# A change to a kernel

A Trainium2 kernel in Tile. Each change is traced through the code before it is run; then its result is given, and at the end why.

## The inputs

From the reference program:

~~~python
kernel_name = 'mk_seq_postln_d1_jaxref_r8_7f11da'
def setup_inputs(seed: int=0):
    np.random.seed(seed)
    _w = jnp.asarray
    def _L0_attn_setup():
        import jax, jax.numpy as jnp
        import numpy as np
        B, S, E, H = (2, 256, 256, 16)
        D = E // H
        NEG = -1e+30
        def alibi_slopes(n_heads):
            return jnp.asarray(2.0 ** (-8.0 * np.arange(1, n_heads + 1) / n_heads), dtype=jnp.float32)
        key = jax.random.key(seed)
        ks = jax.random.split(key, 5)
        sc = 0.02
        return {'x': jax.random.normal(ks[0], (B, S, E), dtype=jnp.float32), 'Wq': jax.random.normal(ks[1], (E, E), dtype=jnp.float32) * sc, 'Wk': jax.random.normal(ks[2], (E, E), dtype=jnp.float32) * sc, 'Wv': jax.random.normal(ks[3], (E, E), dtype=jnp.float32) * sc, 'Wo': jax.random.normal(ks[4], (E, E), dtype=jnp.float32) * sc, 'bo': jnp.zeros((E,), dtype=jnp.float32)}
    _L0_attn_in = _L0_attn_setup()
    def _L0_ffn_setup():
        import jax, jax.numpy as jnp
        import numpy as np
        H = 256
        E = 64
        I = 64
        SI = 64
        TOP_K = 8
        B, T = (2, 64)
        key = jax.random.key(seed)
        ks = jax.random.split(key, 8)
        s = 0.02
        return {'h': jax.random.normal(ks[0], (B, T, H), jnp.float32), 'gate_w': jax.random.normal(ks[1], (E, H), jnp.float32) * s, 'gu_w': jax.random.normal(ks[2], (E, 2 * I, H), jnp.float32) * s, 'dp_w': jax.random.normal(ks[3], (E, H, I), jnp.float32) * s, 'sh_gate_w': jax.random.normal(ks[4], (SI, H), jnp.float32) * s, 'sh_up_w': jax.random.normal(ks[5], (SI, H), jnp.float32) * s, 'sh_down_w': jax.random.normal(ks[6], (H, SI), jnp.float32) * s, 'sh_gate1_w': jax.random.normal(ks[7], (1, H), jnp.float32) * s}
    _L0_ffn_in = _L0_ffn_setup()
    _d = {'L0_attn_x': _L0_attn_in['x'], 'L0_attn_Wq': _L0_attn_in['Wq'], 'L0_attn_Wk': _L0_attn_in['Wk'], 'L0_attn_Wv': _L0_attn_in['Wv'], 'L0_attn_Wo': _L0_attn_in['Wo'], 'L0_attn_bo': _L0_attn_in['bo'], 'L0_ffn_gate_w': _L0_ffn_in['gate_w'], 'L0_ffn_gu_w': _L0_ffn_in['gu_w'], 'L0_ffn_dp_w': _L0_ffn_in['dp_w'], 'L0_ffn_sh_gate_w': _L0_ffn_in['sh_gate_w'], 'L0_ffn_sh_up_w': _L0_ffn_in['sh_up_w'], 'L0_ffn_sh_down_w': _L0_ffn_in['sh_down_w'], 'L0_ffn_sh_gate1_w': _L0_ffn_in['sh_gate1_w']}
    _x0 = _d['L0_attn_x']
    _d['L0_attn_x'] = jax.random.normal(jax.random.fold_in(jax.random.key(seed), 1), (4, 512, 256), dtype=_x0.dtype)
    del _x0
    return _d
~~~

## The kernel

This version passes the check below. Parts that the changes do not touch are left out, as marked.

~~~python
from contextlib import ExitStack
import concourse.bass as bass
import concourse.tile as tile
from concourse import mybir
from concourse.masks import make_identity
from concourse._compat import with_exitstack
FP = mybir.dt.float32
I32 = mybir.dt.int32
BF = mybir.dt.bfloat16
AF = mybir.ActivationFunctionType
ALU = mybir.AluOpType
AX = mybir.AxisListType
P = 128
HEADS, HD = 16, 16
TOP = 8
NEG = -1.0e30
BIG = 3.0e38
EPS = 1.0e-5
LIMIT = 1.0e30
AFTER = mybir.DependencyInfo(mybir.DependencyClass.Sync, mybir.DependencyReason.DATA)
SLOTS = 112
QUAD = 4
MOVE = 4
LAG = 2
def slope(h):
    return 2.0 ** (-8.0 * (h + 1) / HEADS)
@with_exitstack
def general_path(
    ctx: ExitStack,
    tc: tile.TileContext,
    x, wq, wk, wv, wo, bo, qscale, gate, gu, dp, shgu, shdp, out,
):
    nc = tc.nc
    B, S, E = x.shape
    NT = S // P
    KC = E // P
    NE = gate.shape[2] - 1
    NP = NE // 2
    GUC = 4
    DPC = 8
    const = ctx.enter_context(tc.tile_pool(name="g_const", bufs=1))
    wpool = ctx.enter_context(tc.tile_pool(name="g_wpool", bufs=1))
    xpool = ctx.enter_context(tc.tile_pool(name="g_xpool", bufs=3))
    apool = ctx.enter_context(tc.tile_pool(name="g_apool", bufs=1))
    tpool = ctx.enter_context(tc.tile_pool(name="g_tpool", bufs=2))
    ppool = ctx.enter_context(tc.tile_pool(name="g_ppool", bufs=2))
    small = ctx.enter_context(tc.tile_pool(name="g_small", bufs=4))
    mpool = ctx.enter_context(tc.tile_pool(name="g_mpool", bufs=3))
    dram = ctx.enter_context(tc.tile_pool(name="g_dram", bufs=2, space=bass.MemoryType.DRAM))
    ps_s = ctx.enter_context(tc.tile_pool(name="g_ps_s", bufs=2, space=bass.MemoryType.PSUM))
    ps_a = ctx.enter_context(tc.tile_pool(name="g_ps_a", bufs=2, space=bass.MemoryType.PSUM))
    ps_m = ctx.enter_context(tc.tile_pool(name="g_ps_m", bufs=1, space=bass.MemoryType.PSUM))
    xs = {}
    def load_x(b):
        xs[b] = xpool.tile([P, NT, E], FP, tag="x", name=f"x_{b}")
        nc.sync.dma_start(out=xs[b], in_=x[b].rearrange("(t p) e -> p t e", p=P))
    load_x(0)
    w_sb = {}
    for name, src in (("q", wq), ("k", wk), ("v", wv), ("o", wo)):
        w_sb[name] = wpool.tile([P, KC, E], FP, tag=f"w{name}", name=f"w{name}_sb")
        nc.sync.dma_start(out=w_sb[name], in_=src.rearrange("(c p) n -> p c n", p=P))
    qs = const.tile([P, 4], FP, name="qs")
    nc.sync.dma_start(out=qs, in_=qscale)
    bo_b = const.tile([P, E], FP, name="bo_b")
    nc.sync.dma_start(out=bo_b, in_=bo.to_broadcast([P, E]))
    gate_sb = wpool.tile([P, KC, NE + 1], FP, name="gate_sb")
    nc.sync.dma_start(out=gate_sb, in_=gate)
    gu_sb, dp_sb = [], []
    for c in range(NP // GUC):
        g_t = wpool.tile([P, GUC, KC, 2, P], FP, tag=f"gu{c}", name=f"gu_sb{c}")
        nc.sync.dma_start(out=g_t, in_=gu[:, c * GUC : (c + 1) * GUC])
        gu_sb.append(g_t)
        if c % (DPC // GUC) == 0:
            d = c * GUC // DPC
            d_t = wpool.tile([P, DPC, E], FP, tag=f"dp{d}", name=f"dp_sb{d}")
            nc.sync.dma_start(out=d_t, in_=dp[:, d * DPC : (d + 1) * DPC])
            dp_sb.append(d_t)
    shgu_sb = wpool.tile([P, KC, 2, 64], FP, name="shgu_sb")
    nc.sync.dma_start(out=shgu_sb, in_=shgu)
    shdp_sb = wpool.tile([64, E], FP, name="shdp_sb")
    nc.sync.dma_start(out=shdp_sb, in_=shdp)
    ident = const.tile([P, P], FP, name="ident")
    make_identity(nc, ident)
    dist = const.tile([P, S], FP, name="dist")
# ... lines 85 to 92 left out
    mhalf = const.tile([P, NT], FP, name="mhalf")
    nc.gpsimd.memset(mhalf, -0.5)
    def transpose_in(src, b, what):
        dst = tpool.tile([P, KC, S], FP, tag=what, name=f"{what}_{b}", bufs=2 if what == "x1T" else 1)
        for c in range(KC):
            pt = ps_a.tile([P, S], FP, tag="a", name=f"pt_{what}_{b}_{c}")
            for t in range(NT):
                nc.tensor.transpose(pt[:, t * P : (t + 1) * P], src[:, t, c * P : (c + 1) * P], ident)
            nc.scalar.copy(dst[:, c, :], pt)
        return dst
    def layernorm(r, b, n):
        st = small.tile([P, NT, 6], FP, tag="st", name=f"st{n}_{b}")
        mv = small.tile([P, NT, 2], FP, tag="mv", name=f"mv{n}_{b}")
        for t in range(NT):
            nc.vector.bn_stats(out=st[:, t, :], in_=r[:, t, :])
            nc.vector.bn_aggr(out=mv[:, t, :], in_=st[:, t, :])
        ve = small.tile([P, NT], FP, tag="ve", name=f"ve{n}_{b}")
        nc.vector.tensor_scalar(ve, mv[:, :, 1], EPS, None, ALU.add)
        rstd = small.tile([P, NT], FP, tag="rstd", name=f"rstd{n}_{b}")
        nc.gpsimd.tensor_tensor(rstd, ve, mhalf, ALU.pow)
        for t in range(NT):
            nc.vector.tensor_scalar(
                r[:, t, :], r[:, t, :], mv[:, t, 0:1], rstd[:, t : t + 1], ALU.subtract, ALU.mult
            )
    routed = {}
    def attention(b):
        xb = xs[b]
        if b + 1 < B:
            load_x(b + 1)
        xT = transpose_in(xb, b, "xT")
        yield
        qT = apool.tile([P, KC, 2, S], FP, tag="qT", name=f"qT_{b}")
        kT = apool.tile([P, KC, S], FP, tag="kT", name=f"kT_{b}")
        for c in range(KC):
            pq = ps_a.tile([P, S], FP, tag="a", name=f"pq_{b}_{c}")
# ... lines 128 to 136 left out
            pk = ps_a.tile([P, S], FP, tag="a", name=f"pk_{b}_{c}")
# ... lines 138 to 144 left out
        va = apool.tile([P, NT, HEADS, HD + 1], FP, tag="va", name=f"va_{b}")
        nc.gpsimd.memset(va[:, :, :, HD : HD + 1], 1.0)
        for t2 in range(0, NT, 2):
            pv = ps_a.tile([P, 2, E], FP, tag="a", name=f"pv_{b}_{t2}")
# ... lines 149 to 160 left out
        cx = apool.tile([P, NT, E], FP, tag="cx", name=f"cx_{b}")
        def scores(c, par, rr, t):
            w = (t + 1) * P
            pr = ppool.tile([P, 2, S], FP, tag="pr", name=f"pr_{b}_{c}_{par}_{rr}_{t}", bufs=3)
            nm = small.tile([P, 2], FP, tag="nm", name=f"nm_{b}_{c}_{par}_{rr}_{t}")
            sc = []
            for j in range(2):
                r0 = 32 * (rr + j)
                s_ps = ps_s.tile([P, S], FP, tag="s", name=f"s_{b}_{c}_{par}_{rr}_{t}_{j}")
# ... lines 170 to 185 left out
        def context(c, par, rr, t, pr):
            w = (t + 1) * P
            prT = ppool.tile([P, 2, S], FP, tag="prT", name=f"prT_{b}_{c}_{par}_{rr}_{t}")
            for j in range(2):
                pt = ps_a.tile([P, S], FP, tag="a", name=f"pt_{b}_{c}_{par}_{rr}_{t}_{j}")
                for kb in range(t + 1):
                    nc.tensor.transpose(
                        pt[:, kb * P : (kb + 1) * P], pr[:, j, kb * P : (kb + 1) * P], ident
                    )
                nc.scalar.copy(prT[:, j, :w], pt[:, :w])
            av = ps_a.tile([P, 2, HD + 1], FP, tag="a", name=f"av_{b}_{c}_{par}_{rr}_{t}")
            for j in range(2):
                h = 8 * c + 2 * (rr + j) + par
                for kb in range(t + 1):
                    nc.tensor.matmul(
                        av[:, j, :], prT[:, j, kb * P : (kb + 1) * P], va[:, kb, h, :],
                        start=(kb == 0), stop=(kb == t),
                    )
            rs = small.tile([P, 2, 1], FP, tag="rs", name=f"rs_{b}_{c}_{par}_{rr}_{t}")
            nc.vector.reciprocal(rs, av[:, :, HD : HD + 1])
            heads = cx[:, t, :].rearrange("p (c r q d) -> p c q r d", c=KC, r=4, q=2, d=HD)
            nc.vector.tensor_tensor(
                heads[:, c, par, rr : rr + 2, :], av[:, :, 0:HD], rs.to_broadcast([P, 2, HD]), ALU.mult
            )
        before = None
# ... lines 211 to 222 left out
        for t2 in range(0, NT, 2):
            po = ps_a.tile([P, 2, E], FP, tag="a", name=f"po_{b}_{t2}")
# ... lines 225 to 232 left out
        x1T = transpose_in(xb, b, "x1T")
        yield
        pl = ps_a.tile([P, NT, NE + 1], FP, tag="a", name=f"pl_{b}")
# ... lines 236 to 241 left out
        lg = apool.tile([P, NT, NE + 1], FP, tag="lg", name=f"lg_{b}")
        nc.vector.tensor_copy(lg, pl)
        m8 = small.tile([P, NT, TOP], FP, tag="m8", name=f"m8_{b}")
        rest = apool.tile([P, NT, NE], FP, tag="rest", name=f"rest_{b}")
        nmx = small.tile([P, NT], FP, tag="nmx", name=f"nmx_{b}")
        wt = apool.tile([P, NT, NE + 1], FP, tag="wt", name=f"wt_{b}")
# ... lines 248 to 258 left out
        sm = small.tile([P, NT], FP, tag="sm", name=f"sm_{b}")
# ... lines 260 to 268 left out
        pw = ps_a.tile([P, S], FP, tag="a", name=f"pw_{b}")
        for t in range(NT):
            nc.tensor.transpose(pw[: NE + 1, t * P : (t + 1) * P], wt[:, t, :], ident)
        wT = apool.tile([NE + 1, S], FP, tag="wT", name=f"wT_{b}")
        nc.scalar.copy(wT, pw[: NE + 1, :])
        wd = dram.tile([NE + 1, S], FP, tag="wd", name=f"wd_{b}")
# ... lines 275 to 277 left out
    def moe(b):
        x1, x1T, wd = routed.pop(b)
        acc = [ps_m.tile([P, 2, E], FP, tag=f"acc{i}", name=f"acc_{b}_{i}") for i in range(NT // 2)]
        def broadcast(p):
            wb = mpool.tile([P, S], FP, tag="wb", name=f"wb_{b}_{p}", bufs=4)
            for e in range(2 if p < NP else 1):
                nc.sync.dma_start(
                    out=wb[64 * e : 64 * e + 64, :],
                    in_=wd[2 * p + e : 2 * p + e + 1, :].to_broadcast([64, S]),
                )
            return wb
        def up(p, wb):
            m = P if p < NP else 64
            gp = ps_m.tile([P, S], FP, tag="g", name=f"g_{b}_{p}")
            uq = ps_m.tile([P, S], FP, tag="u", name=f"u_{b}_{p}")
# ... lines 293 to 296 left out
            a = mpool.tile([P, S], FP, tag="ma", name=f"ma_{b}_{p}")
            v = mpool.tile([P, S], FP, tag="mv", name=f"mvu_{b}_{p}", bufs=2)
# ... lines 299 to 302 left out
            return a
        def down(p, a):
            m = P if p < NP else 64
            w = dp_sb[p // DPC][:, p % DPC, :] if p < NP else shdp_sb
            for t in range(NT):
                nc.tensor.matmul(
                    acc[t // 2][:, t % 2, :], a[:m, t * P : (t + 1) * P], w,
                    start=(p == 0 and t % 2 == 0), stop=(p == NP), skip_group_check=True,
                )
# ... lines 312 to 326 left out
    for _ in attention(0):
# ... lines 328 to 331 left out
        for p, _ in enumerate(moe(b)):
            while n < (p + 1) * 40 // 31 and next(beside, beside) is not beside:
                n += 1
        for _ in beside:
# ... lines 336 to 353 left out
):
    nc = tc.nc
    fast = ctx.enter_context(ExitStack())
    B, S, E = x.shape
    NT = S // P
    KC = E // P
    NE = gate.shape[2] - 1
    NP = NE // 2
    GUC = 4
    NQ = NE // QUAD
    ROWS = SLOTS * NE
    const = fast.enter_context(tc.tile_pool(name="const", bufs=1))
    wpool = fast.enter_context(tc.tile_pool(name="wpool", bufs=1))
    xpool = fast.enter_context(tc.tile_pool(name="xpool", bufs=1))
    apool = fast.enter_context(tc.tile_pool(name="apool", bufs=1))
    tpool = fast.enter_context(tc.tile_pool(name="tpool", bufs=1))
    ppool = fast.enter_context(tc.tile_pool(name="ppool", bufs=1))
    small = fast.enter_context(tc.tile_pool(name="small", bufs=3))
    mpool = fast.enter_context(tc.tile_pool(name="mpool", bufs=2))
    dram = fast.enter_context(tc.tile_pool(name="dram", bufs=1, space=bass.MemoryType.DRAM))
    ps_a = fast.enter_context(tc.tile_pool(name="ps_a", bufs=2, space=bass.MemoryType.PSUM))
    ps_m = fast.enter_context(tc.tile_pool(name="ps_m", bufs=1, space=bass.MemoryType.PSUM))
    xs = {}
    def load_x(b):
        xs[b] = xpool.tile([P, NT, E], FP, tag=f"x{b}", name=f"x_{b}")
        nc.sync.dma_start(out=xs[b], in_=x[b].rearrange("(t p) e -> p t e", p=P))
    load_x(0)
    w_sb = {}
    def load_w(name, src):
        w_sb[name] = wpool.tile([P, KC, E], FP, tag=f"w{name}", name=f"w{name}_sb")
        nc.sync.dma_start(out=w_sb[name], in_=src.rearrange("(c p) n -> p c n", p=P))
    load_w("q", wq)
    load_w("k", wk)
    qs = const.tile([P, 4], FP, name="qs")
    nc.sync.dma_start(out=qs, in_=qscale)
    load_w("v", wv)
    bo_b = const.tile([P, E], FP, name="bo_b")
    nc.sync.dma_start(out=bo_b, in_=bo.to_broadcast([P, E]))
    load_x(1)
    load_w("o", wo)
    gate_sb = wpool.tile([P, KC, NE + 1], FP, name="gate_sb")
    nc.sync.dma_start(out=gate_sb, in_=gate)
    shgu_sb = wpool.tile([P, KC, 2, 64], FP, name="shgu_sb")
    nc.sync.dma_start(out=shgu_sb, in_=shgu)
    shdp_sb = wpool.tile([64, E], FP, name="shdp_sb")
    nc.sync.dma_start(out=shdp_sb, in_=shdp)
    rows_in = [dram.tile([ROWS, E], FP, name=f"rows_in{i}") for i in range(3)]
    rows_out = [dram.tile([ROWS, E], FP, name=f"rows_out{i}") for i in range(B)]
    zero = mpool.tile([SLOTS, QUAD, E], FP, tag="xq", name="zero", bufs=3)
    nc.vector.memset(zero, 0.0)
    def clear(i):
        for q in range(NQ):
            nc.sync.dma_start(
                out=rows_in[i].rearrange("(s e) h -> s e h", e=NE)[:, q * QUAD : (q + 1) * QUAD, :], in_=zero
            )
# ... lines 409 to 411 left out
    for c in range(NP // GUC):
        g_t = wpool.tile([P, GUC, KC, 2, P], FP, tag=f"gu{c}", name=f"gu_sb{c}")
# ... lines 414 to 418 left out
    ident = const.tile([P, P], FP, name="ident")
    make_identity(nc, ident)
    own = const.tile([P, 2], FP, name="own")
    nc.vector.tensor_scalar(own, qs[:, 0:2], 0.0, None, ALU.not_equal)
    pos = const.tile([P, NT], FP, name="pos")
# ... lines 424 to 427 left out
    decay = const.tile([P, NT, HEADS], FP, name="decay")
# ... lines 429 to 431 left out
    least = const.tile([P, NT, HEADS], FP, name="least")
    nc.vector.tensor_scalar(least, decay, 1.0, None, ALU.max)
    keep = const.tile([P, P], FP, name="keep")
# ... lines 435 to 438 left out
    fine = const.tile([P, NT, 4, 1], FP, name="fine")
    nc.gpsimd.memset(fine, 1.0)
    fits = const.tile([P, NT], FP, name="fits")
    nc.gpsimd.memset(fits, 1.0)
    ones = const.tile([P, P], BF, name="ones")
    nc.gpsimd.memset(ones, 1.0)
    before = const.tile([P, P], BF, name="before")
# ... lines 446 to 448 left out
    number = const.tile([P, NE], FP, name="number")
# ... lines 450 to 452 left out
    va = const.tile([P, NT, HEADS, 2 * HD], FP, name="va")
    nc.gpsimd.memset(va, 0.0)
    nc.vector.tensor_copy(va[:, :, :, HD], decay)
    def transpose_in(src, b, what, pool, tag):
        dst = pool.tile([P, KC, S], FP, tag=tag, name=f"{what}_{b}")
        pt = ps_a.tile([P, KC, S], FP, tag="a", name=f"pt_{what}_{b}")
        for c in range(KC):
            for t in range(NT):
                nc.tensor.transpose(pt[:, c, t * P : (t + 1) * P], src[:, t, c * P : (c + 1) * P], ident)
        nc.scalar.copy(dst[:, 0, :], pt[:, 0, :])
        nc.vector.tensor_copy(dst[:, 1, :], pt[:, 1, :])
        return dst
    def layernorm(r, name):
        n = r.shape[1]
        st = small.tile([P, n, 6], FP, tag=f"st{n}", name=f"st_{name}")
        mv = small.tile([P, n, 2], FP, tag=f"mv{n}", name=f"mv_{name}")
        for t in range(n):
            nc.vector.bn_stats(out=st[:, t, :], in_=r[:, t, :])
        for t in range(n):
            nc.vector.bn_aggr(out=mv[:, t, :], in_=st[:, t, :])
        ve = small.tile([P, n], FP, tag=f"ve{n}", name=f"ve_{name}")
        nc.vector.tensor_scalar(ve, mv[:, :, 1], EPS, None, ALU.add)
        rstd = small.tile([P, n], FP, tag=f"rstd{n}", name=f"rstd_{name}")
        step = small.tile([P, n], FP, tag=f"step{n}", name=f"step_{name}")
        nc.vector.tensor_scalar(rstd.bitcast(I32), ve.bitcast(I32), 1, None, ALU.arith_shift_right)
        nc.vector.tensor_scalar(
            rstd.bitcast(I32), rstd.bitcast(I32), -1.0, float(0x5F3759DF), ALU.mult, ALU.add
        )
        for _ in range(3):
            nc.vector.scalar_tensor_tensor(step, rstd, -0.5, rstd, ALU.mult, ALU.mult)
            nc.vector.tensor_tensor(step, step, ve, ALU.mult)
            nc.vector.scalar_tensor_tensor(rstd, step, 1.5, rstd, ALU.add, ALU.mult)
        for t in range(n):
            nc.vector.tensor_scalar(
                r[:, t, :], r[:, t, :], mv[:, t, 0:1], rstd[:, t : t + 1], ALU.subtract, ALU.mult
            )
    def attention(b, alone):
        xb = xs[b]
        xT = transpose_in(xb, b, "xT", tpool, "xT")
        yield
        qT = apool.tile([P, KC, 2, S], FP, tag="qT", name=f"qT_{b}")
        kT = apool.tile([P, KC, S], FP, tag="kT", name=f"kT_{b}")
        for c in range(KC):
            ps = ps_a.tile([P, 2, S], FP, tag="a", name=f"pqk_{b}_{c}")
            for i, n in enumerate("qk"):
                for kc in range(KC):
                    nc.tensor.matmul(
                        ps[:, i, :], w_sb[n][:, kc, c * P : (c + 1) * P], xT[:, kc, :],
                        start=(kc == 0), stop=(kc == KC - 1),
                    )
# ... lines 503 to 506 left out
        pv = ps_a.tile([P, NT, HEADS, HD], FP, tag="a", name=f"pv_{b}")
        for t in range(NT):
            for kc in range(KC):
                nc.tensor.matmul(
                    pv[:, t], xT[:, kc, t * P : (t + 1) * P], w_sb["v"][:, kc, :],
                    start=(kc == 0), stop=(kc == KC - 1),
                )
        for t in range(NT):
            nc.vector.tensor_tensor(
                va[:, t, :, 0:HD], pv[:, t], decay[:, t, :, None].to_broadcast([P, HEADS, HD]), ALU.mult
            )
        nc.gpsimd.tensor_tensor(xb, xb, bo_b[:, None, :].to_broadcast([P, NT, E]), ALU.add)
        yield
        cx = tpool.tile([P, NT, E], FP, tag="xT", name=f"cx_{b}")
        probs = {}
        def exps(c, par, kb):
            w = S - kb * P
            pr = ppool.tile([P, 4, w], FP, tag=f"pr{kb}", name=f"pr_{b}_{c}_{par}_{kb}")
            probs[c, par, kb] = pr
            for r2 in range(0, 4, 2):
                s_ps = ps_a.tile([P, 2, S], FP, tag="a", name=f"sT_{b}_{c}_{par}_{kb}_{r2}")
                for r in range(2):
                    rows = slice(32 * (r2 + r), 32 * (r2 + r) + 32)
                    nc.tensor.matmul(
                        s_ps[:, r, :w], kT[rows, c, kb * P : (kb + 1) * P], qT[rows, c, par, kb * P :],
                        start=True, stop=True,
                    )
                nc.scalar.activation(pr[:, r2 : r2 + 2, :], s_ps[:, :, :w], AF.Exp, scale=1.0 / HD**0.5)
            nc.vector.tensor_tensor(
                pr[:, :, 0:P], pr[:, :, 0:P], keep[:, None, :].to_broadcast([P, 4, P]), ALU.mult
            )
        def context(c, par, kb, av):
            pr = probs.pop((c, par, kb))
            for r in range(4):
                nc.tensor.matmul(
                    av[32 * r : 32 * r + 32, kb * P :], va[:, kb, 8 * c + 2 * r + par, :], pr[:, r, :],
                    start=(kb == 0), stop=(kb == NT - 1), skip_group_check=True,
                )
        def normalize(c, par, avs, pt):
            for t in range(NT):
                nc.tensor.transpose(pt[:, t * P : (t + 1) * P], avs[:, t * P : (t + 1) * P], ident)
            pt = pt.rearrange("p (t r d) -> p t r d", t=NT, r=4)
            rs = small.tile([P, NT, 4, 1], FP, tag="rs", name=f"rs_{b}_{c}_{par}")
            rel = small.tile([P, NT, 4, 1], FP, tag="rel", name=f"rel_{b}_{c}_{par}")
            nc.vector.reciprocal(rs, pt[:, :, :, HD : HD + 1])
            heads = cx.rearrange("p t (c r q d) -> p c q t r d", c=KC, r=4, q=2, d=HD)
            nc.vector.tensor_tensor(
                heads[:, c, par], pt[:, :, :, 0:HD], rs.to_broadcast([P, NT, 4, HD]), ALU.mult
            )
            bound = least.rearrange("p t (c r q) -> p c q t r", c=KC, r=4, q=2)
# ... lines 557 to 559 left out
        def sums(c, par, ps):
            avs = ppool.tile([P, S], FP, tag="avs", name=f"avs_{b}_{c}_{par}")
            nc.scalar.copy(avs, ps)
            return avs
        groups = [(c, par) for c in range(KC) for par in range(2)]
        old = ready = None
        for m, new in enumerate(groups + [None]):
            if m < alone or m == alone == len(groups):
                av = ps_m.tile([P, S], FP, tag="gu", name=f"av_{b}_{m}") if old else None
                for kb in range(NT):
                    if old:
                        context(*old, kb, av)
                    if new:
                        exps(*new, kb)
                    if kb == 0 and ready:
                        normalize(*ready, ps_m.tile([P, S], FP, tag="x", name=f"pt_c_{b}_{m}"))
                        ready = None
                    if new:
                        yield
                if old:
                    ready = (*old, sums(*old, av))
                if not new:
                    yield
            else:
                if old:
                    av = ps_a.tile([P, 2, S], FP, tag="a", name=f"av_{b}_{m}")[:, 0, :]
                    for kb in range(NT):
                        context(*old, kb, av)
                    if ready:
                        normalize(*ready, ps_a.tile([P, 2, S], FP, tag="a", name=f"pt_c_{b}_{m}")[:, 1, :])
                    ready = (*old, sums(*old, av))
                    yield
                if new:
                    exps(*new, 0)
                    yield
                if ready and new:
                    normalize(*ready, ps_a.tile([P, 2, S], FP, tag="a", name=f"pt_d_{b}_{m}")[:, 0, :])
# ... lines 597 to 603 left out
        normalize(*ready, ps_a.tile([P, 2, S], FP, tag="a", name=f"pt_c_{b}")[:, 0, :])
# ... lines 605 to 607 left out
        po = ps_a.tile([P, NT, E], FP, tag="a", name=f"po_{b}")
        for t in range(NT):
            for kc in range(KC):
                nc.tensor.matmul(
                    po[:, t, :], cxT[:, kc, t * P : (t + 1) * P], w_sb["o"][:, kc, :],
                    start=(kc == 0), stop=(kc == KC - 1),
                )
            if t % 2:
                nc.vector.tensor_tensor(xb[:, t - 1 : t + 1, :], po[:, t - 1 : t + 1, :], xb[:, t - 1 : t + 1, :], ALU.add)
        yield
    routed = {}
    def route(b):
        xb = xs[b]
        for t in range(0, NT, 2):
            layernorm(xb[:, t : t + 2, :], f"1_{b}_{t}")
            yield
        x1T = transpose_in(xb, b, "x1T", tpool, "x1T")
        yield
        pl = ps_a.tile([P, NT, NE + 1], FP, tag="a", name=f"pl_{b}")
        for t in range(NT):
            for kc in range(KC):
                nc.tensor.matmul(
                    pl[:, t, :], x1T[:, kc, t * P : (t + 1) * P], gate_sb[:, kc, :],
                    start=(kc == 0), stop=(kc == KC - 1),
                )
        lg = apool.tile([P, NT, NE + 1], FP, tag="lg", name=f"lg_{b}")
        nc.vector.tensor_copy(lg, pl)
        yield
        m8 = small.tile([P, NT, TOP], FP, tag="m8", name=f"m8_{b}")
        rest = apool.tile([P, NT, NE], FP, tag="rest", name=f"rest_{b}")
        for t in range(NT):
            nc.vector.max(out=m8[:, t, :], in_=lg[:, t, 0:NE])
            nc.vector.match_replace(
                out=rest[:, t, :], in_to_replace=m8[:, t, :], in_values=lg[:, t, 0:NE], imm_value=-BIG
            )
        chosen = apool.tile([P, NT, NE], BF, tag="chosen", name=f"chosen_{b}")
        nc.vector.tensor_tensor(chosen, rest, lg[:, :, 0:NE], ALU.not_equal)
        yield
        slot = ps_a.tile([P, NT, NE], FP, tag="a", name=f"slot_{b}")
        nc.tensor.matmul(slot, before, chosen, start=True, stop=False, skip_group_check=True)
        for t in range(NT - 1):
            nc.tensor.matmul(
                slot[:, t + 1 :, :], ones, chosen[:, t : t + 1, :].to_broadcast([P, NT - 1 - t, NE]),
                start=False, stop=(t == NT - 2), skip_group_check=True,
            )
        row = apool.tile([P, NT, NE], FP, tag="row", name=f"row_{b}")
        nc.vector.scalar_tensor_tensor(
            row, slot, float(NE), number[:, None, :].to_broadcast([P, NT, NE]), ALU.mult, ALU.add
        )
        nc.vector.tensor_tensor(row, row, chosen, ALU.mult)
        r8 = small.tile([P, NT, TOP], FP, tag="r8", name=f"r8_{b}", bufs=4)
        for t in range(NT):
            nc.vector.max(out=r8[:, t, :], in_=row[:, t, :])
        nc.vector.scalar_tensor_tensor(fits, r8[:, :, 0], ROWS + 0.5, fits, ALU.is_le, ALU.mult)
        routed[b] = [row, rest, r8]
        yield
        sig = small.tile([P, NT, 1], FP, tag="sig", name=f"sig_{b}", bufs=4)
        nc.scalar.activation(sig, lg[:, :, NE : NE + 1], AF.Tanh, scale=0.5)
        nc.vector.tensor_scalar(sig, sig, 0.25, 0.25, ALU.mult, ALU.add)
        half = ps_a.tile([64, 2, S], FP, tag="a", name=f"sh_{b}")
        for which in range(2):
            for kc in range(KC):
                nc.tensor.matmul(
                    half[:, which, :], shgu_sb[:, kc, which, :], x1T[:, kc, :], start=(kc == 0), stop=(kc == KC - 1)
                )
        sa = apool.tile([64, S], FP, tag="sa", name=f"sa_{b}", bufs=3)
        nc.scalar.activation(sa, half[:, 0, :], AF.Tanh, scale=0.5)
        nc.vector.scalar_tensor_tensor(sa, sa, 1.0, half[:, 0, :], ALU.add, ALU.mult)
        nc.vector.tensor_tensor(sa, half[:, 1, :], sa, ALU.mult)
        nmx = small.tile([P, NT], FP, tag="nmx", name=f"nmx_{b}")
        nc.vector.tensor_scalar(nmx, m8[:, :, 0], -1.0, None, ALU.mult)
        for t in range(NT):
            nc.scalar.activation(
                rest[:, t, :], lg[:, t, 0:NE], AF.Exp, bias=nmx[:, t : t + 1], scale=1.0
            )
        routed[b] += [sa, sig]
        yield
    weighted = {}
    def weights(b):
        row, rest, r8 = routed[b][0:3]
        w8 = small.tile([P, NT, TOP], FP, tag="w8", name=f"w8_{b}", bufs=4)
        weighted[b] = w8
        for t in range(NT):
            pick = apool.tile([P, TOP, NE], FP, tag="pick", name=f"pick_{b}_{t}")
            for k in range(TOP):
                nc.vector.scalar_tensor_tensor(
                    pick[:, k, :], row[:, t, :], r8[:, t, k : k + 1], rest[:, t, :], ALU.is_equal, ALU.mult
                )
            nc.vector.tensor_reduce(w8[:, t, :], pick, AX.X, ALU.add)
            yield
        sm = small.tile([P, NT, 1], FP, tag="sm", name=f"sm_{b}")
        nc.vector.tensor_reduce(sm, w8, AX.X, ALU.add)
        nc.vector.reciprocal(sm, sm)
        nc.vector.scalar_tensor_tensor(w8, w8, 0.5, sm.to_broadcast([P, NT, TOP]), ALU.mult, ALU.mult)
        yield
    moves = [(t, k) for t in range(NT) for k in range(0, TOP, MOVE)]
    def rows_of(b, t, k, what, last):
        at = small.tile([P, MOVE], I32, tag="at", name=f"at_{what}_{b}_{t}_{k}", bufs=6)
        nc.vector.tensor_scalar(at, routed[b][2][:, t, k : k + MOVE], 1.0, last, ALU.subtract, ALU.min)
        return at
    scattered = {}
# ... lines 709 to 721 left out
    def experts(alone):
        steps = [(b, q) for b in range(B) for q in range(NQ)]
        def load(n):
            b, q = steps[n]
            xq = mpool.tile([SLOTS, QUAD, E], FP, tag="xq", name=f"xq_{b}_{q}", bufs=3)
            src = rows_in[b % 3].rearrange("(s e) h -> s e h", e=NE)
            i = nc.sync.dma_start(out=xq, in_=src[:, q * QUAD : (q + 1) * QUAD, :]).ins
            for m in scattered[b]:
                tc.add_manual_dep(i, m.name, AFTER)
            return xq
        def load_down(n):
            b, q = steps[n]
            dq = mpool.tile([P, QUAD // 2, E], FP, tag="dq", name=f"dq_{b}_{q}", bufs=3)
            nc.sync.dma_start(out=dq, in_=dp[:, 2 * q : 2 * q + 2, :])
            return dq
        def transposes(n, j, xq):
            b, q = steps[n]
            if b >= alone and j:
                ps = ps_a.tile([P, 2, S], FP, tag="a", name=f"px_{b}_{q}_{j}")[:, 0, 0 : 4 * SLOTS]
            else:
                ps = ps_m.tile([P, 4 * SLOTS], FP, tag="x", name=f"px_{b}_{q}_{j}")
            ps = ps.rearrange("p (e c s) -> p e c s", e=2, c=KC)
            for e in range(2):
                for c in range(KC):
                    nc.tensor.transpose(
                        ps[:, e, c, :], xq[:, 2 * j + e, c * P : (c + 1) * P], ident[:SLOTS, :SLOTS]
                    )
            xt = mpool.tile([P, 2, KC, SLOTS], FP, tag=f"xt{j}", name=f"xt_{b}_{q}_{j}")
            if j == 0:
                nc.scalar.copy(xt, ps)
            else:
                nc.vector.tensor_copy(xt, ps)
            return xt
        def up(n, j, xt, gu_ps):
            p = 2 * steps[n][1] + j
            for which in range(2):
                for kc in range(KC):
                    for e in range(2):
                        nc.tensor.matmul(
                            gu_ps[64 * e : 64 * e + 64, j, which, :],
                            gu_sb[p // GUC][:, p % GUC, kc, which, 64 * e : 64 * e + 64], xt[:, e, kc, :],
                            start=(kc == 0), stop=(kc == KC - 1), skip_group_check=True,
                        )
        def gated(n, gu_ps):
            a = mpool.tile([P, 2, SLOTS], FP, tag="ma", name="ma_{}_{}".format(*steps[n]))
            nc.scalar.activation(a, gu_ps[:, :, 0, :], AF.Tanh, scale=0.5)
            nc.vector.scalar_tensor_tensor(a, a, 1.0, gu_ps[:, :, 0, :], ALU.add, ALU.mult)
            nc.vector.tensor_tensor(a, gu_ps[:, :, 1, :], a, ALU.mult)
            return a
        def down(n, a, dq):
            b, q = steps[n]
            ys = ps_m.tile([SLOTS, 2, 2, E], FP, tag="y", name=f"y_{b}_{q}")
            for j in range(2):
                for e in range(2):
                    nc.tensor.matmul(
                        ys[:, e, j, :], a[64 * e : 64 * e + 64, j, :], dq[64 * e : 64 * e + 64, j, :],
                        start=True, stop=True,
                    )
            yq = mpool.tile([SLOTS, 2, 2, E], FP, tag="yq", name=f"yq_{b}_{q}")
            nc.scalar.copy(yq.rearrange("s j e h -> s e j h"), ys)
            dst = rows_out[b].rearrange("(s e) h -> s e h", e=NE)
            nc.scalar.dma_start(
                out=dst[:, q * QUAD : (q + 1) * QUAD, :], in_=yq.rearrange("s j e h -> s (j e) h")
            )
        def shared(b):
            sa, sig = routed[b][3:5]
            sd = ps_a.tile([P, NT, E], FP, tag="a", name=f"sd_{b}")
            for t in range(NT):
                nc.tensor.matmul(sd[:, t, :], sa[:, t * P : (t + 1) * P], shdp_sb, start=True, stop=True)
            for t in range(NT):
                nc.vector.scalar_tensor_tensor(
                    xs[b][:, t, :], sd[:, t, :], sig[:, t, :], xs[b][:, t, :], ALU.mult, ALU.add
                )
        rows = {n: load(n) for n in range(3)}
        wd = {n: load_down(n) for n in range(2)}
        yield
        xts = [transposes(0, j, rows[0]) for j in range(2)]
        late = None
        for n, (b, q) in enumerate(steps):
            if n + 3 < len(steps):
                rows[n + 3] = load(n + 3)
            if b >= alone and q % 2:
                gu_ps = ps_a.tile([P, 2, S], FP, tag="a", name=f"gu_{b}_{q}")[:, 0, 0 : 4 * SLOTS]
            else:
                gu_ps = ps_m.tile([P, 4 * SLOTS], FP, tag="gu", name=f"gu_{b}_{q}")
            gu_ps = gu_ps.rearrange("p (j w s) -> p j w s", j=2, w=2)
            nxt = []
            for j in range(2):
                up(n, j, xts[j], gu_ps)
                if j == 1:
                    a = gated(n, gu_ps)
                if n + 1 < len(steps):
                    nxt.append(transposes(n + 1, j, rows[n + 1]))
                if j == 1:
                    if late is not None:
                        down(*late)
                    late = (n, a, wd.pop(n))
                    if n + 2 < len(steps):
                        wd[n + 2] = load_down(n + 2)
                yield
            xts = nxt
            rows.pop(n)
            if q == 2:
                shared(b)
                yield
        down(*late)
        yield
    def combine(b):
        acc, w8 = xs[b], weighted.pop(b)
        got = {}
        for n in range(len(moves) + LAG):
            if n < len(moves):
                t, k = moves[n]
                at = rows_of(b, t, k, "out", ROWS - 1.0)
                g = mpool.tile([P, MOVE, E], FP, tag="got", name=f"got_{b}_{t}_{k}", bufs=LAG + 1)
                for j in range(MOVE):
                    nc.gpsimd.indirect_dma_start(
                        out=g[:, j, :], out_offset=None, in_=rows_out[b],
                        in_offset=bass.IndirectOffsetOnAxis(ap=at[:, j : j + 1], axis=0),
                        bounds_check=ROWS - 1, oob_is_err=False,
                    )
                got[n] = g
            if n >= LAG:
                t, k = moves[n - LAG]
                g = got.pop(n - LAG)
                for j in range(MOVE):
                    nc.vector.scalar_tensor_tensor(
                        acc[:, t, :], g[:, j, :], w8[:, t, k + j : k + j + 1], acc[:, t, :], ALU.mult, ALU.add
                    )
                if t % 2 and k + MOVE == TOP:
                    yield
                    part = slice(t - 1, t + 1)
                    layernorm(acc[:, part, :], f"2_{b}_{t}")
                    nc.sync.dma_start(
                        out=out[b].rearrange("(t p) e -> p t e", p=P)[:, part, :], in_=acc[:, part, :]
                    )
            yield
    def out_of_range():
        row = const.tile([P, 1], FP, name="row")
        nc.vector.tensor_reduce(row, fine, AX.XYZ, ALU.min)
        nc.vector.tensor_reduce(fits[:, 0:1], fits, AX.X, ALU.min)
        good = const.tile([P, 1], BF, name="good")
        nc.vector.tensor_tensor(good, row, fits[:, 0:1], ALU.mult)
        count = ps_a.tile([P, 2, S], FP, tag="a", name="count")[:, 0, :]
        nc.tensor.matmul(count[0:1, 0:1], good, ones[:, 0:1], start=True, stop=True)
        flag = const.tile([1, 1], mybir.dt.int32, name="flag")
        nc.vector.tensor_scalar(flag, count[0:1, 0:1], P - 0.5, None, ALU.is_lt)
        return nc.values_load(flag, min_val=0, max_val=1)
    def weave(*parts):
        steps = []
        for m, (n, lo, hi, g) in enumerate(parts):
            steps += [(lo + (i + 0.5) / n * (hi - lo), m, g) for i in range(n)]
        for _, _, g in sorted(steps, key=lambda s: s[:2]):
            next(g, None)
        for *_, g in parts:
            for _ in g:
                pass
    attn = [attention(b, n) for b, n in enumerate((NT, NT, 2, 0))]
    find, weigh, send, back = ([f(b) for b in range(B)] for f in (route, weights, dispatch, combine))
    work = experts(2)
    def check_range():
        nonlocal again
        again = out_of_range()
        yield
    again = None
    A, R, W, D, F, C = 24, 7, 5, 8, 33, 12
    with tc.manual_schedule():
        weave(
            (A, 0, 60, attn[0]),
            (A, 60, 120, attn[1]), (R, 60, 84, find[0]), (D, 90, 135, send[0]), (W, 92, 120, weigh[0]),
            (12, 120, 148, attn[2]), (R, 121, 145, find[1]), (D, 150, 195, send[1]), (W, 150, 190, weigh[1]),
            (16, 148, 240, attn[2]), (R, 240, 262, find[2]), (D, 268, 313, send[2]), (W, 268, 300, weigh[2]),
            (30, 243, 345, attn[3]), (R, 345, 367, find[3]), (D, 372, 417, send[3]), (W, 372, 400, weigh[3]),
            (1, 370, 371, check_range()),
            (1, 140, 142, work), (F, 150, 275, work), (F, 275, 400, work), (F, 400, 480, work), (F + 1, 480, 560, work),
            (C, 320, 372, back[0]), (C, 418, 478, back[1]), (C, 488, 556, back[2]), (C, 562, 620, back[3]),
        )
    fast.close()
    with tc.If(again > 0):
        general_path(
            tc, x, wq, wk, wv, wo, bo, qscale, gate, gu, dp, shgu, shdp, out
        )
def kernel(**inputs):
# ... lines 905 to 909 left out
    def layout(a):
        return _np.ascontiguousarray(a)
    x = _np.asarray(inputs["L0_attn_x"])
    b, s, e = x.shape
# ... lines 914 to 917 left out
    ne, i2, _ = gu_w.shape
# ... lines 919 to 942 left out
    args = [
        nc.dram_tensor(f"in_{n}_dram", a.shape, _mybir.dt.from_np(a.dtype), kind="ExternalInput").ap()
        for n, a in arrays.items()
    ]
    args.append(nc.dram_tensor("out_0_dram", x.shape, _mybir.dt.float32, kind="ExternalOutput").ap())
# ... lines 948 to 952 left out
~~~

## The check

Each version is built for the chip and then run in the instruction-level simulator with its race detector on. The run must end, and the outputs must be finite and agree with the reference within bounds. A version can fail by a data race, a semaphore race, a deadlock, NaN or inf, wrong values, a read of memory that it has not written, or a refusal by the build. The simulator fills memory that was never written with NaN and refuses most reads of bytes that still belong to an earlier tile. Tile gives a tile its slot at its first write; tiles of one tag take their slots in the order in which the code first writes them, while other ready work may be reordered; a deadlock over slots is found when the kernel is built.

## Change 1, to the kernel above

~~~diff
--- before.py
+++ after.py
@@ -22,6 +22,7 @@
 QUAD = 4
 MOVE = 4
 LAG = 2
+LATER = 4
 def slope(h):
     return 2.0 ** (-8.0 * (h + 1) / HEADS)
 @with_exitstack
@@ -365,14 +366,14 @@
     const = fast.enter_context(tc.tile_pool(name="const", bufs=1))
     wpool = fast.enter_context(tc.tile_pool(name="wpool", bufs=1))
     xpool = fast.enter_context(tc.tile_pool(name="xpool", bufs=1))
-    apool = fast.enter_context(tc.tile_pool(name="apool", bufs=1))
-    tpool = fast.enter_context(tc.tile_pool(name="tpool", bufs=1))
-    ppool = fast.enter_context(tc.tile_pool(name="ppool", bufs=1))
+    rpool = fast.enter_context(tc.tile_pool(name="rpool", bufs=1))
     small = fast.enter_context(tc.tile_pool(name="small", bufs=3))
     mpool = fast.enter_context(tc.tile_pool(name="mpool", bufs=2))
     dram = fast.enter_context(tc.tile_pool(name="dram", bufs=1, space=bass.MemoryType.DRAM))
     ps_a = fast.enter_context(tc.tile_pool(name="ps_a", bufs=2, space=bass.MemoryType.PSUM))
     ps_m = fast.enter_context(tc.tile_pool(name="ps_m", bufs=1, space=bass.MemoryType.PSUM))
+    early = fast.enter_context(ExitStack())
+    apool = early.enter_context(tc.tile_pool(name="apool", bufs=1))
     xs = {}
     def load_x(b):
         xs[b] = xpool.tile([P, NT, E], FP, tag=f"x{b}", name=f"x_{b}")
@@ -380,7 +381,7 @@
     load_x(0)
     w_sb = {}
     def load_w(name, src):
-        w_sb[name] = wpool.tile([P, KC, E], FP, tag=f"w{name}", name=f"w{name}_sb")
+        w_sb[name] = apool.tile([P, KC, E], FP, tag=f"w{name}", name=f"w{name}_sb")
         nc.sync.dma_start(out=w_sb[name], in_=src.rearrange("(c p) n -> p c n", p=P))
     load_w("q", wq)
     load_w("k", wk)
@@ -450,7 +451,7 @@
     nc.gpsimd.iota(
         number, pattern=[[1, NE]], base=1, channel_multiplier=0, allow_small_or_imprecise_dtypes=True,
     )
-    va = const.tile([P, NT, HEADS, 2 * HD], FP, name="va")
+    va = apool.tile([P, NT, HEADS, 2 * HD], FP, name="va")
     nc.gpsimd.memset(va, 0.0)
     nc.vector.tensor_copy(va[:, :, :, HD], decay)
     def transpose_in(src, b, what, pool, tag):
@@ -488,7 +489,7 @@
             )
     def attention(b, alone):
         xb = xs[b]
-        xT = transpose_in(xb, b, "xT", tpool, "xT")
+        xT = transpose_in(xb, b, "xT", apool, "xT")
         yield
         qT = apool.tile([P, KC, 2, S], FP, tag="qT", name=f"qT_{b}")
         kT = apool.tile([P, KC, S], FP, tag="kT", name=f"kT_{b}")
@@ -517,11 +518,11 @@
             )
         nc.gpsimd.tensor_tensor(xb, xb, bo_b[:, None, :].to_broadcast([P, NT, E]), ALU.add)
         yield
-        cx = tpool.tile([P, NT, E], FP, tag="xT", name=f"cx_{b}")
+        cx = apool.tile([P, NT, E], FP, tag="xT", name=f"cx_{b}")
         probs = {}
         def exps(c, par, kb):
             w = S - kb * P
-            pr = ppool.tile([P, 4, w], FP, tag=f"pr{kb}", name=f"pr_{b}_{c}_{par}_{kb}")
+            pr = apool.tile([P, 4, w], FP, tag=f"pr{kb}", name=f"pr_{b}_{c}_{par}_{kb}")
             probs[c, par, kb] = pr
             for r2 in range(0, 4, 2):
                 s_ps = ps_a.tile([P, 2, S], FP, tag="a", name=f"sT_{b}_{c}_{par}_{kb}_{r2}")
@@ -558,17 +559,20 @@
             nc.vector.scalar_tensor_tensor(fine, rs, 1.0 / LIMIT, fine, ALU.is_ge, ALU.mult)
             nc.vector.scalar_tensor_tensor(fine, rel, LIMIT, fine, ALU.is_le, ALU.mult)
         def sums(c, par, ps):
-            avs = ppool.tile([P, S], FP, tag="avs", name=f"avs_{b}_{c}_{par}")
+            avs = apool.tile([P, S], FP, tag="avs", name=f"avs_{b}_{c}_{par}")
             nc.scalar.copy(avs, ps)
             return avs
         groups = [(c, par) for c in range(KC) for par in range(2)]
         old = ready = None
         for m, new in enumerate(groups + [None]):
             if m < alone or m == alone == len(groups):
-                av = ps_m.tile([P, S], FP, tag="gu", name=f"av_{b}_{m}") if old else None
+                if old:
+                    av = ps_m.tile([P, (1 + m % 2) * S], FP, tag="y" if m % 2 else "gu", name=f"av_{b}_{m}")[:, 0:S]
                 for kb in range(NT):
                     if old:
                         context(*old, kb, av)
+                    if old and kb == NT - 1:
+                        sets = sums(*old, av)
                     if new:
                         exps(*new, kb)
                     if kb == 0 and ready:
@@ -577,7 +581,7 @@
                     if new:
                         yield
                 if old:
-                    ready = (*old, sums(*old, av))
+                    ready = (*old, sets)
                 if not new:
                     yield
             else:
@@ -621,7 +625,7 @@
         for t in range(0, NT, 2):
             layernorm(xb[:, t : t + 2, :], f"1_{b}_{t}")
             yield
-        x1T = transpose_in(xb, b, "x1T", tpool, "x1T")
+        x1T = transpose_in(xb, b, "x1T", apool, "x1T")
         yield
         pl = ps_a.tile([P, NT, NE + 1], FP, tag="a", name=f"pl_{b}")
         for t in range(NT):
@@ -630,17 +634,17 @@
                     pl[:, t, :], x1T[:, kc, t * P : (t + 1) * P], gate_sb[:, kc, :],
                     start=(kc == 0), stop=(kc == KC - 1),
                 )
-        lg = apool.tile([P, NT, NE + 1], FP, tag="lg", name=f"lg_{b}")
+        lg = rpool.tile([P, NT, NE + 1], FP, tag="lg", name=f"lg_{b}")
         nc.vector.tensor_copy(lg, pl)
         yield
         m8 = small.tile([P, NT, TOP], FP, tag="m8", name=f"m8_{b}")
-        rest = apool.tile([P, NT, NE], FP, tag="rest", name=f"rest_{b}")
+        rest = rpool.tile([P, NT, NE], FP, tag="rest", name=f"rest_{b}")
         for t in range(NT):
             nc.vector.max(out=m8[:, t, :], in_=lg[:, t, 0:NE])
             nc.vector.match_replace(
                 out=rest[:, t, :], in_to_replace=m8[:, t, :], in_values=lg[:, t, 0:NE], imm_value=-BIG
             )
-        chosen = apool.tile([P, NT, NE], BF, tag="chosen", name=f"chosen_{b}")
+        chosen = rpool.tile([P, NT, NE], BF, tag="chosen", name=f"chosen_{b}")
         nc.vector.tensor_tensor(chosen, rest, lg[:, :, 0:NE], ALU.not_equal)
         yield
         slot = ps_a.tile([P, NT, NE], FP, tag="a", name=f"slot_{b}")
@@ -650,7 +654,7 @@
                 slot[:, t + 1 :, :], ones, chosen[:, t : t + 1, :].to_broadcast([P, NT - 1 - t, NE]),
                 start=False, stop=(t == NT - 2), skip_group_check=True,
             )
-        row = apool.tile([P, NT, NE], FP, tag="row", name=f"row_{b}")
+        row = rpool.tile([P, NT, NE], FP, tag="row", name=f"row_{b}")
         nc.vector.scalar_tensor_tensor(
             row, slot, float(NE), number[:, None, :].to_broadcast([P, NT, NE]), ALU.mult, ALU.add
         )
@@ -670,7 +674,7 @@
                 nc.tensor.matmul(
                     half[:, which, :], shgu_sb[:, kc, which, :], x1T[:, kc, :], start=(kc == 0), stop=(kc == KC - 1)
                 )
-        sa = apool.tile([64, S], FP, tag="sa", name=f"sa_{b}", bufs=3)
+        sa = rpool.tile([64, S], FP, tag="sa", name=f"sa_{b}", bufs=3)
         nc.scalar.activation(sa, half[:, 0, :], AF.Tanh, scale=0.5)
         nc.vector.scalar_tensor_tensor(sa, sa, 1.0, half[:, 0, :], ALU.add, ALU.mult)
         nc.vector.tensor_tensor(sa, half[:, 1, :], sa, ALU.mult)
@@ -682,13 +686,14 @@
             )
         routed[b] += [sa, sig]
         yield
+    late = {}
     weighted = {}
     def weights(b):
         row, rest, r8 = routed[b][0:3]
         w8 = small.tile([P, NT, TOP], FP, tag="w8", name=f"w8_{b}", bufs=4)
         weighted[b] = w8
         for t in range(NT):
-            pick = apool.tile([P, TOP, NE], FP, tag="pick", name=f"pick_{b}_{t}")
+            pick = rpool.tile([P, TOP, NE], FP, tag="pick", name=f"pick_{b}_{t}")
             for k in range(TOP):
                 nc.vector.scalar_tensor_tensor(
                     pick[:, k, :], row[:, t, :], r8[:, t, k : k + 1], rest[:, t, :], ALU.is_equal, ALU.mult
@@ -731,6 +736,8 @@
             return xq
         def load_down(n):
             b, q = steps[n]
+            if late:
+                return late["dp"][:, 2 * q : 2 * q + 2, :]
             dq = mpool.tile([P, QUAD // 2, E], FP, tag="dq", name=f"dq_{b}_{q}", bufs=3)
             nc.sync.dma_start(out=dq, in_=dp[:, 2 * q : 2 * q + 2, :])
             return dq
@@ -796,7 +803,7 @@
         wd = {n: load_down(n) for n in range(2)}
         yield
         xts = [transposes(0, j, rows[0]) for j in range(2)]
-        late = None
+        behind = None
         for n, (b, q) in enumerate(steps):
             if n + 3 < len(steps):
                 rows[n + 3] = load(n + 3)
@@ -813,9 +820,9 @@
                 if n + 1 < len(steps):
                     nxt.append(transposes(n + 1, j, rows[n + 1]))
                 if j == 1:
-                    if late is not None:
-                        down(*late)
-                    late = (n, a, wd.pop(n))
+                    if behind is not None:
+                        down(*behind)
+                    behind = (n, a, wd.pop(n))
                     if n + 2 < len(steps):
                         wd[n + 2] = load_down(n + 2)
                 yield
@@ -824,16 +831,17 @@
             if q == 2:
                 shared(b)
                 yield
-        down(*late)
+        down(*behind)
         yield
     def combine(b):
         acc, w8 = xs[b], weighted.pop(b)
         got = {}
-        for n in range(len(moves) + LAG):
+        pool, lag = (late["pool"], LATER) if late else (mpool, LAG)
+        for n in range(len(moves) + lag):
             if n < len(moves):
                 t, k = moves[n]
                 at = rows_of(b, t, k, "out", ROWS - 1.0)
-                g = mpool.tile([P, MOVE, E], FP, tag="got", name=f"got_{b}_{t}_{k}", bufs=LAG + 1)
+                g = pool.tile([P, MOVE, E], FP, tag="got", name=f"got_{b}_{t}_{k}", bufs=lag + 1)
                 for j in range(MOVE):
                     nc.gpsimd.indirect_dma_start(
                         out=g[:, j, :], out_offset=None, in_=rows_out[b],
@@ -841,9 +849,9 @@
                         bounds_check=ROWS - 1, oob_is_err=False,
                     )
                 got[n] = g
-            if n >= LAG:
-                t, k = moves[n - LAG]
-                g = got.pop(n - LAG)
+            if n >= lag:
+                t, k = moves[n - lag]
+                g = got.pop(n - lag)
                 for j in range(MOVE):
                     nc.vector.scalar_tensor_tensor(
                         acc[:, t, :], g[:, j, :], w8[:, t, k + j : k + j + 1], acc[:, t, :], ALU.mult, ALU.add
@@ -876,26 +884,33 @@
         for *_, g in parts:
             for _ in g:
                 pass
-    attn = [attention(b, n) for b, n in enumerate((NT, NT, 2, 0))]
+    def turn():
+        early.close()
+        late["pool"] = fast.enter_context(tc.tile_pool(name="late", bufs=1))
+        late["dp"] = late["pool"].tile([P, NP, E], FP, name="dp_sb")
+        for c in range(0, NP, 2 * GUC):
+            nc.sync.dma_start(out=late["dp"][:, c : c + 2 * GUC, :], in_=dp[:, c : c + 2 * GUC, :])
+        yield
+    def check_range():
+        late["again"] = out_of_range()
+        yield
+    attn = [attention(b, n) for b, n in enumerate((NT, NT, 1, 0))]
     find, weigh, send, back = ([f(b) for b in range(B)] for f in (route, weights, dispatch, combine))
     work = experts(2)
-    def check_range():
-        nonlocal again
-        again = out_of_range()
-        yield
-    again = None
-    A, R, W, D, F, C = 24, 7, 5, 8, 33, 12
+    A, R, W, D, F, C = 24, 7, 5, 8, 33, 10 + 2
     with tc.manual_schedule():
         weave(
-            (A, 0, 60, attn[0]),
-            (A, 60, 120, attn[1]), (R, 60, 84, find[0]), (D, 90, 135, send[0]), (W, 92, 120, weigh[0]),
-            (12, 120, 148, attn[2]), (R, 121, 145, find[1]), (D, 150, 195, send[1]), (W, 150, 190, weigh[1]),
-            (16, 148, 240, attn[2]), (R, 240, 262, find[2]), (D, 268, 313, send[2]), (W, 268, 300, weigh[2]),
-            (30, 243, 345, attn[3]), (R, 345, 367, find[3]), (D, 372, 417, send[3]), (W, 372, 400, weigh[3]),
-            (1, 370, 371, check_range()),
-            (1, 140, 142, work), (F, 150, 275, work), (F, 275, 400, work), (F, 400, 480, work), (F + 1, 480, 560, work),
-            (C, 320, 372, back[0]), (C, 418, 478, back[1]), (C, 488, 556, back[2]), (C, 562, 620, back[3]),
+            (A, 0, 56, attn[0]),
+            (A, 56, 110, attn[1]), (R, 56, 80, find[0]), (D, 82, 122, send[0]), (W, 84, 110, weigh[0]),
+            (12, 110, 137, attn[2]), (R, 110, 136, find[1]), (D, 138, 182, send[1]), (W, 140, 175, weigh[1]),
+            (18, 137, 225, attn[2]), (R, 225, 260, find[2]), (D, 262, 307, send[2]), (W, 264, 300, weigh[2]),
+            (30, 228, 325, attn[3]), (R, 325, 362, find[3]), (D, 364, 408, send[3]), (W, 366, 395, weigh[3]),
+            (1, 363, 364, turn()), (1, 520, 521, check_range()),
+            (1, 128, 130, work), (F, 137, 255, work), (F, 255, 375, work), (F, 375, 450, work),
+            (F + 1, 450, 525, work),
+            (C, 308, 360, back[0]), (C + 2, 409, 452, back[1]), (C + 2, 458, 523, back[2]), (C + 2, 530, 590, back[3]),
         )
+        again = late["again"]
     fast.close()
     with tc.If(again > 0):
         general_path(
~~~

### Trace

1. The hunks in order:
   - `LATER = 4` is added.
   - `tpool` and `ppool` go; `rpool` comes; `apool` is opened last, inside `early`.
   - q/k/v/o weights, `va`, `xT`, `cx`, `pr*`, `avs` and `x1T` now live in `apool`.
   - `lg`, `rest`, `chosen`, `row`, `sa` and `pick` move to `rpool`.
   - The `av` of an alone group alternates between PSUM tags `gu` and `y`, and `sums` runs before the last `exps`.
   - `late` becomes a dict; the local of `experts` is renamed `behind`.
   - `load_down` may return a slice of resident `dp_sb`.
   - `combine` picks its pool and lag.
   - `turn()` closes `apool` and opens `late`; `check_range` moves to 520; batch 2 gets `alone` 1; the weave has new times.

2. Names. Does any printed fast-path line still use a removed pool? The uses of `tpool`, `ppool` and `wpool` for the moved tiles are all rewritten. The transpose that makes `cxT` is left out, so its pool cannot be read here. In `experts` no assignment to `late` remains, so `if late:` reads the closure, set by `late = {}` before any generator starts. `late["again"]` is written at 520.5, before `again = late["again"]`.

3. PSUM. `ps_a` holds two slots of [P,2,S] FP, two banks each: 4 banks. `ps_m` holds `gu` (1), `x` (1) and `y` (2): 4. The new `av` for odd m is [P, 2*S], 4 KiB, the size of `ys`, so `y` does not grow. `[:, 0:S]` is one bank, within the one-bank rule for a matmul output.

4. Alone loop, batch 0. m=0: `old` is None, `av` is unset but unread. m=1: `av` is in `y`; context for kb 0..3; at kb=3 `sets = sums(...)` after the last context matmul, so all accumulation is in. m=2: `av` in `gu`; at kb=0 `normalize(*ready)` reads `avs` of m=1, and at kb=3 the one `avs` slot is rewritten. The read comes first. m=4 takes the first branch, uses `gu`, and sets `sets` too. In each trip `context` reads `pr{kb}` before `exps(new, kb)` rewrites it, so single slots suffice.

5. Could `av` in `y` or `gu` meet the experts' tiles across a yield? `attn[1]` takes its last tick near 109. `work` only loads at 129 and first transposes after 137. Batch 2 has `alone` 1, so its only alone trip is m=0, which makes no `av`; later trips use `ps_a`. No overlap.

6. Tick counts. `route` has 7 yields and R=7. `weights` has 5. `combine` has 8+2+2=12 at lag 2 and 8+4+2=14 at lag 4, matching C and C+2. `experts` has 1 + 4*33 + 1, matching. Attention is partly left out; `attn[3]` keeps 30 ticks and its path. For `alone` 1, m=0 yields 4 and m=1 takes the else branch. The old allotments 24/28/30 for `alone` 4/2/0 fit seven other yields, with else trips of six when a normalize follows and five at m=0. Then `alone` 1 needs 7+4+18+1=30, and 12+18=30 is allotted. This is an inference from counts, not a hidden line.

7. Release of `apool` at 363.5. `attn[3]` last ticks near 323.4 and `find[3]` at 359.4; its seventh tick contains the last `x1T` read, in `half`. Weights, `va`, `cx`, `pr*` have no later printed user. `weigh` and `shared` run later, but read `row`, `rest`, `r8`, `sa`, `sig`, now in `rpool` or `small`. That is why `rpool` exists. The hidden part of dispatch is not guessed at.

8. Can the DMA into `dp_sb` overwrite bytes still being read? Tile carries slot releases over all accessors into waits, and every accessor precedes `turn` in code order. The sync queue may stall there, but PE, ScalarE and VectorE work before it needs nothing issued later on sync. So neither race nor cycle follows.

9. Space. `apool`: weights 8, `va` 8, `xT` 4, `x1T` 4, `qT` 8, `kT` 4, `pr` 20, `avs` 2 = 58 KiB. `late`: `dp_sb` 32*256*4 = 32 KiB, `got` 5*4 = 20 KiB, 52 KiB. The rest in bytes: `wpool` 68104, `xpool` 16384, `rpool` 11792, `mpool` 47872, const about 3460, small about 2200. With 59392 that is about 209200 bytes of the usable space (the Trainium skill's SBUF page gives about 208 KiB). It is close, but the set of tiles is the old one moved among pools, and `late` is smaller than what it replaces.

10. `dp_sb` contents. Loop c = 0, 8, 16, 24 writes all 32 pairs before any `load_down` after `turn` returns `[:, 2q:2q+2, :]`, shape [P,2,E], the same as `dq`. Older `dq` tiles remain in `mpool` until `down` has read them. Matmul operands keep partitions 64e..64e+63.

11. `combine`. `back[0]` starts near 310 with `late` empty: `mpool`, lag 2, through about 358. `back[1]` starts after 409: lag 4, 5 slots, at most 5 live (n-4..n). Consumption at n pops n-4, so trip n+1 finds a slot. Last trip n=11 pops move 7.

12. Producers before consumers. `scattered[0]` ends by 122, load at 129. Batch 1 loads begin at work tick 27, about 235, after 182; batch 2 about 355, after 307; batch 3 about 437, after 408. Last `down` of batches 0..3: about 260, 378, 453, 524; combines begin 308, 409, 458, 530. `shared(1)` about 279, `shared(2)` 390, `shared(3)` 465: each after its dispatch and before its combine. `sa_3` at 359 reuses the slot of `sa_0`, read near 160.

13. Single `rest` and `row`: `weigh[0]` ends by 110, `rest_1` is written near 127; `weigh[1]` ends 175, `rest_2` near 247; `weigh[2]` ends 300, `find[3]` starts 325. Closed.

14. No fault was found. The riskiest new access is the write of `dp_sb` over the former `apool` bytes, closed by `turn()` at 363.5, after the last `x1T` read at 359.4, and by Tile's releases. What remains is the tight space and hidden lines. The forecast is a pass.

Verdict before the run: it passes the check (chance of passing: 83 in 100).

### Result

The version passed the check. It also gave the right result on a Trainium2 chip.

## Why change 1 passed

A near version deadlocked:

~~~text
DeadlockException: Deadlock detected!
Tile dq_0_15_2584 (needed by I-2585, InstDMACopy from kernel.py::742) is waiting for a slot of tag 'dq' of pool 'mpool' (bufs=3); all of that tag's slots are held by dq_0_12_2343, dq_0_13_2402, dq_0_14_2484.
Tile kT_3_2510 (needed by I-2518, InstTensorCopy from kernel.py::506) is waiting for a slot of tag 'kT' of pool 'apool' (bufs=1); all of that tag's slots are held by cxT_2_2363.
Tile pt_x1T_2_2546 (needed by I-2547, InstMatmult from kernel.py::462) is waiting for a slot of tag 'a' of pool 'ps_a' (bufs=2); all of that tag's slots are held by pqk_3_0_2511, pqk_3_1_2537.
[cut]
~~~

From that version to this one:

~~~diff
--- before.py
+++ after.py
@@ -904,5 +904,5 @@
             (A, 56, 110, attn[1]), (R, 56, 80, find[0]), (D, 82, 122, send[0]), (W, 84, 110, weigh[0]),
             (12, 110, 137, attn[2]), (R, 110, 136, find[1]), (D, 138, 182, send[1]), (W, 140, 175, weigh[1]),
-            (17, 137, 225, attn[2]), (R, 225, 260, find[2]), (D, 262, 307, send[2]), (W, 264, 300, weigh[2]),
+            (18, 137, 225, attn[2]), (R, 225, 260, find[2]), (D, 262, 307, send[2]), (W, 264, 300, weigh[2]),
             (30, 228, 325, attn[3]), (R, 325, 362, find[3]), (D, 364, 408, send[3]), (W, 366, 395, weigh[3]),
             (1, 363, 364, turn()), (1, 520, 521, check_range()),
~~~

The tightest place is the tick count of `attn[2]`. With `alone` lowered to 1 the generator has more steps, and `weave` must run its last step before `attn[3]` starts at 228. The parts `(12, 110, 137, attn[2])` and `(18, 137, 225, attn[2])` give 30 ticks. That last step traces the `po` matmuls, which read `cxT`, and adds the result into `xb`.

With 17 only 29 ticks were given. The remaining step fell to the drain at the end of `weave`, `for *_, g in parts`, after everything else. The message fits. `kT_3_2510` waits for the one `kT` slot, held by `cxT_2_2363`, whose remaining readers come only in the drain, later in code order than `kT_3`. `pqk_3_0_2511` and `pqk_3_1_2537` then hold both `a` slots, since their copies wait for `kT_3` (the message names this for I-2518), so `pt_x1T_2_2546` waits. The `dq` wait is likely downstream, with `down` queued behind the blocked TensorE work.

The deciding rule comes from the code and the message: a generator short of ticks leaves its last reads to the drain, behind a later batch's claim on the same single slot. The earlier kernel was protected by 12 + 16 = 28 ticks for `alone` 2.

The trace in hindsight. The forecast was right. Step 6 decided it: 12+18=30 ticks for `alone` 1, an inference across left-out lines that the near version at 29 supports. It did not say what a missing tick would do, and step 14 named `dp_sb` instead as the riskiest place.

Step 6 is false in "five at m=0": with seven other yields, 7+5+18+1 is 31, while the 30 allotted to `attn[3]` needs four.

The pass settles the doubts of steps 8 and 9, the release of `apool` and the space, in the build and the check; the chip run also gave the right result. Where `cxT` lives, left open in step 2, is shown by the message: tag `kT` of `apool`.

To carry over. When a change alters how many yields a generator makes under a hand-written weave, recount its ticks against its allotment: a shortfall defers its last reads to the drain, where a single-slot tag wanted by the next batch can deadlock the build.
